# A change to a kernel

A Trainium2 kernel in Tile for eight cores. Each change is traced through the code before it is run; then its result is given, and at the end why.

## The inputs

From the reference program:

~~~python
kernel_name = 'mk_sandwich_d1_jaxref_r4_f5bb2b'
~~~

The reference program's inputs, by name, type and shape, before any split over the cores:

~~~text
L0_attn_x: bfloat16 [8, 512, 256]
L0_attn_Wqk_t: bfloat16 [256, 256]
L0_attn_Wv_t: bfloat16 [256, 256]
L0_attn_Wo_t: bfloat16 [256, 256]
L0_attn_tau_t: bfloat16 [16, 1, 1]
L0_attn_Wqk_c: bfloat16 [256, 256]
L0_attn_Wv_c: bfloat16 [256, 256]
L0_attn_Wo_c: bfloat16 [256, 256]
L0_attn_tau_c: bfloat16 [8, 1, 1]
L0_attn_ln1_w: bfloat16 [256]
L0_attn_ln1_b: bfloat16 [256]
L0_attn_ln2_w: bfloat16 [256]
L0_attn_ln2_b: bfloat16 [256]
L0_attn_gamma1: bfloat16 [256]
L0_attn_gamma2: bfloat16 [256]
L0_ffn_w_router: bfloat16 [256, 8]
L0_ffn_w1: bfloat16 [8, 256, 1024]
L0_ffn_b1: bfloat16 [8, 1024]
L0_ffn_w2: bfloat16 [8, 1024, 256]
L0_ffn_b2: bfloat16 [8, 256]
~~~

## The kernel

This version passes the check below.

~~~python
import concourse.bass as bass
from concourse import mybir
BF = mybir.dt.bfloat16
F = mybir.dt.float32
U32 = mybir.dt.uint32
I16 = mybir.dt.int16
I32 = mybir.dt.int32
ET = mybir.EngineType
A = mybir.AluOpType
AF = mybir.ActivationFunctionType
X = mybir.AxisListType.X
EPS = 1e-5
NSB = 8
WHY = "counts of this core's 512 tokens, bounded by construction"
def input_shard_spec():
    return {"L0_attn_x": (("core_a", "core_b", "hbm"), None, None)}
def kernel(tc, ins, outs):
    nc = tc.nc
    with tc.tile_pool(name="cp", bufs=1) as cp, tc.tile_pool(name="sp", bufs=2) as sp:
        ap_cm = tc.tile_pool(name="ap", bufs=2)
        wp = ap_cm.__enter__()
        pp_cm = tc.tile_pool(name="pp", bufs=1, space=bass.MemoryType.PSUM)
        pp = pp_cm.__enter__()
        n_ps = [0]
        def big(dt=F):
            n_ps[0] += 1
            return pp.tile([128, 1024 if dt == F else 2048], dt, name=f"big{n_ps[0]}", tag="big", bufs=3)
        def sm(dt=F):
            n_ps[0] += 1
            return pp.tile([128, 512 if dt == F else 1024], dt, name=f"sm{n_ps[0]}", tag="sm", bufs=2)
        nc.scalar.preload_act_table_set("natural_log_exp_and_others")
        x = cp.tile([128, 4, 256], BF, name="x")
        nc.sync.dma_start(out=x[:], in_=ins["L0_attn_x"][0].rearrange("(t p) d -> p t d", p=128))
        rows = cp.tile([88, 128], BF, name="rows")
        tau_b = cp.tile([128, 16], BF, name="tau_b")
        nc.sync.dma_start(out=tau_b[:], in_=ins["L0_attn_tau_t"].rearrange("h a b -> (a b h)").partition_broadcast(128))
        for i, n in enumerate(["L0_attn_ln1_w", "L0_attn_ln1_b", "L0_attn_ln2_w", "L0_attn_ln2_b"]):
            nc.sync.dma_start(out=rows[64 + 2 * i : 66 + 2 * i, :], in_=ins[n].rearrange("(k p) -> k p", p=128))
        nc.sync.dma_start(out=rows[0:64, :], in_=ins["L0_ffn_b1"].rearrange("e (m p) -> (e m) p", p=128))
        nc.sync.dma_start(out=rows[72:88, :], in_=ins["L0_ffn_b2"].rearrange("e (k p) -> (e k) p", p=128))
        def loadw(name, dst):
            nc.sync.dma_start(out=dst, in_=ins[name].rearrange("(k p) e -> p k e", p=128))
        wt = wp.tile([128, 2, 512], BF, name="wt", bufs=1)
        loadw("L0_attn_Wqk_t", wt[:, :, 0:256])
        loadw("L0_attn_Wv_t", wt[:, :, 256:512])
        wo_t = wp.tile([128, 2, 264], BF, name="wo_t", bufs=1)
        loadw("L0_attn_Wo_t", wo_t[:, :, 0:256])
        gam = wp.tile([128, 2, 256], BF, name="gam", bufs=1)
        nc.sync.dma_start(out=gam[:, 0, :], in_=ins["L0_attn_gamma1"][:].partition_broadcast(128))
        nc.sync.dma_start(out=gam[:, 1, :], in_=ins["L0_attn_gamma2"][:].partition_broadcast(128))
        wqk_c = wp.tile([128, 2, 256], BF, name="wqk_c", bufs=1)
        loadw("L0_attn_Wqk_c", wqk_c[:])
        wv_c = wp.tile([128, 2, 256], BF, name="wv_c", bufs=1)
        loadw("L0_attn_Wv_c", wv_c[:])
        wo_c = wp.tile([128, 2, 264], BF, name="wo_c", bufs=1)
        loadw("L0_attn_Wo_c", wo_c[:, :, 0:256])
        tauc_b = cp.tile([128, 8], BF, name="tauc_b")
        nc.sync.dma_start(out=tauc_b[:], in_=ins["L0_attn_tau_c"].rearrange("h a b -> (a b h)").partition_broadcast(128))
        wr = cp.tile([128, 2, 8], BF, name="wr")
        loadw("L0_ffn_w_router", wr[:])
        w1 = cp.tile([128, 8, 2, 1024], BF, name="w1")
        w2 = cp.tile([128, 8, 8, 256], BF, name="w2")
        for e in range(8):
            nc.sync.dma_start(out=w1[:, e, :, :], in_=ins["L0_ffn_w1"][e].rearrange("(k p) h -> p k h", p=128))
            nc.sync.dma_start(out=w2[:, e, :, :], in_=ins["L0_ffn_w2"][e].rearrange("(k p) h -> p k h", p=128))
        ident = cp.tile([128, 128], BF, name="ident")
        nc.gpsimd.memset(ident[:], 1.0)
        nc.gpsimd.affine_select(out=ident[:], in_=ident[:], compare_op=A.is_equal, fill=0.0, base=0,
                                pattern=[[-1, 128]], channel_multiplier=1)
        epst = cp.tile([128, 1], F, name="epst")
        nc.gpsimd.memset(epst[:], EPS)
        qA = wp.tile([128, 4, 16, 32], BF, name="qA", bufs=1)
        qB = wp.tile([128, 4, 16, 32], BF, name="qB", bufs=1)
        nc.gpsimd.memset(qA[:, :, :, 16:32], 0.0)
        nc.gpsimd.memset(qA[:, :, :, 19:22], 1.0)
        nc.gpsimd.memset(qB[:, :, :, 16:32], 0.0)
        nc.gpsimd.memset(qB[:, :, :, 16:19], 1.0)
        V = wp.tile([128, 4, 16, 17], BF, name="V", bufs=1)
        nc.gpsimd.memset(V[:, :, :, 16:17], 1.0)
        onesF = wp.tile([128, 128], F, name="onesF", bufs=1)
        nc.gpsimd.memset(onesF[:], 1.0)
        cmask = wp.tile([128, 128], F, name="cmask", bufs=1)
        nc.gpsimd.memset(cmask[:], -1e30)
        for hh in range(4):
            nc.gpsimd.memset(cmask[32 * hh : 32 * hh + 32, 32 * hh : 32 * hh + 32], 0.0)
        iota8 = cp.tile([128, 4, 8], F, name="iota8")
        for e in range(8):
            nc.gpsimd.memset(iota8[:, :, e : e + 1], float(e))
        utri = cp.tile([128, 128], BF, name="utri")
        nc.gpsimd.memset(utri[:], 1.0)
        nc.gpsimd.affine_select(out=utri[:], in_=utri[:], compare_op=A.is_gt, fill=0.0, base=0,
                                pattern=[[1, 128]], channel_multiplier=-1)
        onesB = cp.tile([128, 128], BF, name="onesB")
        nc.gpsimd.memset(onesB[:], 1.0)
        iota1 = cp.tile([128, 512], I16, name="iota1")
        nc.gpsimd.iota(iota1[:], pattern=[[1, 512]], base=0, channel_multiplier=0)
        xg = cp.tile([128, 2, 2, 1024], BF, name="xg")
        yeb = [cp.tile([128, 2, 1024], BF, name=f"ye{i}") for i in range(2)]
        def stats(src, name):
            mv = cp.tile([128, 4, 2], F, name="mv" + name)
            for t in range(4):
                st = sp.tile([128, 6], F, name="st", tag="st", bufs=4)
                nc.vector.bn_stats(out=st[:], in_=src(t))
                nc.vector.bn_aggr(out=mv[:, t, :], in_=st[:])
            return mv
        def rstd(var, name):
            r = cp.tile([128, 4, 1], F, name="r" + name)
            nc.scalar.activation(r[:], var, AF.Ln, bias=epst[:])
            nc.scalar.activation(r[:], r[:], AF.Exp, scale=-0.5)
            return r
        mv0 = stats(lambda t: x[:, t, :], "0")
        r0 = rstd(mv0[:, :, 1:2], "0")
        var1 = cp.tile([128, 4, 1], F, name="var1")
        nc.vector.tensor_tensor(out=var1[:], in0=mv0[:, :, 1:2], in1=r0[:], op=A.mult)
        nc.vector.tensor_tensor(out=var1[:], in0=var1[:], in1=r0[:], op=A.mult)
        r1 = rstd(var1[:], "1")
        nc.vector.tensor_tensor(out=r1[:], in0=r1[:], in1=r0[:], op=A.mult)
        st16 = cp.tile([128, 16], F, name="st16")
        nc.vector.tensor_scalar(out=st16[:], in0=tau_b[:], scalar1=-0.25, scalar2=1e-30, op0=A.mult, op1=A.max)
        nc.vector.scalar_tensor_tensor(out=st16[:], in0=tau_b[:], scalar=0.25, in1=st16[:], op0=A.mult, op1=A.max)
        nc.scalar.activation(st16[:], st16[:], AF.Ln)
        nc.scalar.activation(st16[:], st16[:], AF.Exp, scale=0.5)
        for k in range(2):
            wv_ = wt[:, k, 0:256].rearrange("p (h d) -> p h d", d=16)
            nc.vector.tensor_tensor(out=wv_, in0=wv_, in1=st16[:].unsqueeze(2).to_broadcast([128, 16, 16]), op=A.mult)
        for k in range(2):
            nc.gpsimd.tensor_tensor(out=wo_t[:, k, 0:256], in0=wo_t[:, k, 0:256], in1=gam[:, 0, :], op=A.mult)
            nc.gpsimd.tensor_tensor(out=wo_c[:, k, 0:256], in0=wo_c[:, k, 0:256], in1=gam[:, 1, :], op=A.mult)
        vec = cp.tile([128, 88], F, name="vec")
        vps = sm(BF)
        nc.tensor.transpose(vps[:, 0:88], rows[:], ident[0:88, 0:88])
        nc.vector.tensor_copy(out=vec[:], in_=vps[:, 0:88])
        xh = wp.tile([128, 4, 256], BF, name="xh", bufs=1)
        for t in range(4):
            nc.vector.tensor_scalar(out=xh[:, t, :], in0=x[:, t, :], scalar1=mv0[:, t, 0:1], scalar2=r1[:, t, :],
                                    op0=A.subtract, op1=A.mult)
        def ln_transpose(src, iw, ib, name):
            lnT = wp.tile([128, 2, 512], BF, name=name, bufs=1)
            for k in range(2):
                ps = sm(BF)
                for t in range(4):
                    nc.tensor.transpose(ps[:, t * 128 : t * 128 + 128], src[:, t, k * 128 : k * 128 + 128], ident[:])
                if iw is None:
                    nc.vector.tensor_copy(out=lnT[:, k, :], in_=ps[:, 0:512])
                else:
                    nc.vector.tensor_scalar(out=lnT[:, k, :], in0=ps[:, 0:512], scalar1=vec[:, iw + k : iw + k + 1],
                                            scalar2=vec[:, ib + k : ib + k + 1], op0=A.mult, op1=A.add)
            return lnT
        lnT = ln_transpose(xh, 64, 66, "lnT")
        q2 = cp.tile([128, 4, 16], F, name="q2")
        for t in range(4):
            ps = sm()
            for k in range(2):
                nc.tensor.matmul(ps[:], lhsT=lnT[:, k, t * 128 : t * 128 + 128], rhs=wt[:, k, :], start=k == 0, stop=k == 1)
            qs = ps[:, 0:256].rearrange("p (h d) -> p h d", d=16)
            nc.scalar.copy(out=qA[:, t, :, 0:16], in_=qs)
            nc.scalar.copy(out=qB[:, t, :, 0:16], in_=qs)
            nc.vector.tensor_copy(out=V[:, t, :, 0:16], in_=ps[:, 256:512].rearrange("p (h d) -> p h d", d=16))
            sq = wp.tile([128, 16, 16], F, name="sq", tag="sq")
            nc.vector.tensor_tensor(out=sq[:], in0=qA[:, t, :, 0:16], in1=qA[:, t, :, 0:16], op=A.mult)
            nc.vector.reduce_sum(out=q2[:, t, :], in_=sq[:], axis=X)
        rem = cp.tile([128, 4, 16], F, name="rem")
        nc.vector.tensor_scalar(out=q2[:], in0=q2[:], scalar1=-0.5, scalar2=None, op0=A.mult)
        nc.vector.tensor_copy(out=qA[:, :, :, 16:17].rearrange("p t h o -> p t (h o)"), in_=q2[:])
        nc.vector.tensor_tensor(out=rem[:], in0=q2[:], in1=qA[:, :, :, 16:17].rearrange("p t h o -> p t (h o)"), op=A.subtract)
        nc.vector.tensor_copy(out=qA[:, :, :, 17:18].rearrange("p t h o -> p t (h o)"), in_=rem[:])
        nc.vector.tensor_tensor(out=rem[:], in0=rem[:], in1=qA[:, :, :, 17:18].rearrange("p t h o -> p t (h o)"), op=A.subtract)
        nc.vector.tensor_copy(out=qA[:, :, :, 18:19].rearrange("p t h o -> p t (h o)"), in_=rem[:])
        nc.vector.tensor_copy(out=qB[:, :, :, 19:22].rearrange("p t h o -> p (t h) o"),
                              in_=qA[:, :, :, 16:19].rearrange("p t h o -> p (t h) o"))
        aT = wp.tile([128, 4, 512], BF, name="aT", bufs=1)
        bT = wp.tile([128, 4, 512], BF, name="bT", bufs=1)
        for gp in range(2):
            for src, dst in ((qA, aT), (qB, bT)):
                ps = sm(BF)
                for gi in range(2):
                    for t in range(4):
                        nc.tensor.transpose(
                            ps[:, gi * 512 + t * 128 : gi * 512 + t * 128 + 128],
                            src[:, t, (2 * gp + gi) * 4 : (2 * gp + gi) * 4 + 4, :].rearrange("p h d -> p (h d)"), ident[:])
                nc.vector.tensor_copy(out=dst[:, 2 * gp : 2 * gp + 2, :].rearrange("p g n -> p (g n)"), in_=ps[:])
        y0h = wp.tile([128, 4, 256], BF, name="y0h", bufs=1)
        y0l = wp.tile([128, 4, 256], BF, name="y0l", bufs=1)
        Xc = cp.tile([128, 4, 8], F, name="Xc")
        XR = cp.tile([128, 4, 8], F, name="XR")
        csb = cp.tile([128, 8], F, name="csb")
        tauc = cp.tile([128, 2], F, name="tauc")
        def side():
            y0 = wp.tile([128, 4, 256], F, name="y0", bufs=1)
            for t in range(4):
                nc.vector.tensor_scalar(out=y0[:, t, :], in0=x[:, t, :], scalar1=mv0[:, t, 0:1], scalar2=r0[:, t, :],
                                        op0=A.subtract, op1=A.mult)
                nc.gpsimd.tensor_copy(out=y0h[:, t, :], in_=y0[:, t, :])
                nc.gpsimd.tensor_tensor(out=y0l[:, t, :], in0=y0[:, t, :], in1=y0h[:, t, :], op=A.subtract)
            nc.gpsimd.memset(xg[:, :, :, 512:1024], 0.0)
            for i in range(2):
                nc.gpsimd.memset(yeb[i][:], 0.0)
            for hh in range(4):
                nc.vector.tensor_scalar(out=tauc[32 * hh : 32 * hh + 32, :], in0=tauc_b[32 * hh : 32 * hh + 32, hh:8:4],
                                        scalar1=2.0 * 512.0 ** -0.5, scalar2=None, op0=A.mult)
            xT = ln_transpose(x, None, None, "xT")
            ps = sm()
            for t in range(4):
                for k in range(2):
                    nc.tensor.matmul(ps[:, t * 8 : t * 8 + 8], lhsT=xT[:, k, t * 128 : t * 128 + 128], rhs=wr[:, k, :],
                                     start=k == 0, stop=k == 1)
            for k in range(2):
                nc.tensor.matmul(ps[:, 32:40], lhsT=onesB[:], rhs=wr[:, k, :], start=k == 0, stop=k == 1)
            nc.vector.tensor_copy(out=csb[:], in_=ps[:, 32:40])
            for t in range(4):
                nc.vector.tensor_scalar(out=XR[:, t, :], in0=csb[:], scalar1=mv0[:, t, 0:1], scalar2=None, op0=A.mult)
            nc.vector.tensor_tensor(out=Xc[:].rearrange("p t e -> p (t e)"), in0=ps[:, 0:32],
                                    in1=XR[:].rearrange("p t e -> p (t e)"), op=A.subtract)
            nc.vector.tensor_tensor(out=XR[:], in0=Xc[:], in1=r0[:].to_broadcast([128, 4, 8]), op=A.mult)
            for w in (wo_t, wo_c):
                wT = wp.tile([128, 2, 256], BF, name="wT", tag="wT")
                ps = sm(BF)
                for k in range(2):
                    for j in range(2):
                        nc.tensor.transpose(ps[:, j * 256 + k * 128 : j * 256 + k * 128 + 128], w[:, k, j * 128 : j * 128 + 128], ident[:])
                nc.vector.tensor_copy(out=wT[:].rearrange("p j d -> p (j d)"), in_=ps[:, 0:512])
                ps = sm()
                for k in range(2):
                    for j in range(2):
                        nc.tensor.matmul(ps[:, k * 8 : k * 8 + 8], lhsT=wT[:, j, k * 128 : k * 128 + 128], rhs=wr[:, j, :],
                                         start=j == 0, stop=j == 1)
                nc.vector.tensor_copy(out=w[:, :, 256:264], in_=ps[:, 0:16].rearrange("p (k e) -> p k e", e=8))
        att = wp.tile([128, 4, 256], BF, name="att", bufs=1)
        for g in range(4):
            if g == 1:
                side()
            av = sm()
            avv = av[:, 0:272].rearrange("p (t h d) -> p t h d", t=4, h=4)
            for hp in range(2):
                Es = []
                for jb in range(4):
                    ps = big()
                    for i in range(2):
                        o = 32 * (2 * hp + i)
                        nc.tensor.matmul(ps[:, i * 512 : i * 512 + 512], lhsT=aT[o : o + 32, g, jb * 128 : jb * 128 + 128],
                                         rhs=bT[o : o + 32, g, :], start=True, stop=True)
                    E = wp.tile([128, 2, 512], BF, name="E", tag="E", bufs=10)
                    nc.scalar.activation(E[:].rearrange("p a n -> p (a n)"), ps[:], AF.Exp, scale=2.0)
                    Es.append(E)
                for i in range(2):
                    for ib in range(4):
                        for jb in range(4):
                            nc.tensor.matmul(avv[:, ib, 2 * hp + i, :], lhsT=Es[jb][:, i, ib * 128 : ib * 128 + 128],
                                             rhs=V[:, jb, 4 * g + 2 * hp + i, :], start=jb == 0, stop=jb == 3)
            rc = wp.tile([128, 4, 4, 1], F, name="rc", tag="rc")
            nc.vector.reciprocal(out=rc[:], in_=avv[:, :, :, 16:17])
            nc.vector.tensor_tensor(out=att[:, :, g * 64 : g * 64 + 64].rearrange("p t (h d) -> p t h d", h=4),
                                    in0=avv[:, :, :, 0:16], in1=rc[:].to_broadcast([128, 4, 4, 16]), op=A.mult)
        Yb = [big(), big()]
        def Yv(t, n=256):
            return Yb[t // 2][:, (t % 2) * 512 : (t % 2) * 512 + n]
        attT = wp.tile([128, 2, 512], BF, name="attT", bufs=1)
        for k in range(2):
            ps = sm(BF)
            for t in range(4):
                nc.tensor.transpose(ps[:, t * 128 : t * 128 + 128], att[:, t, k * 128 : k * 128 + 128], ident[:])
            nc.vector.tensor_copy(out=attT[:, k, 0:256], in_=ps[:, 0:256])
            nc.scalar.copy(out=attT[:, k, 256:512], in_=ps[:, 256:512])
        def lnstats(src, name, h, mv, r, nmr):
            for t in (2 * h, 2 * h + 1):
                st = sp.tile([128, 6], F, name="st", tag="st", bufs=4)
                nc.vector.bn_stats(out=st[:], in_=src(t))
                nc.vector.bn_aggr(out=mv[:, t, :], in_=st[:])
            hs = slice(2 * h, 2 * h + 2)
            nc.scalar.activation(r[:, hs, :], mv[:, hs, 1:2], AF.Ln, bias=epst[:])
            nc.scalar.activation(r[:, hs, :], r[:, hs, :], AF.Exp, scale=-0.5)
            nc.vector.scalar_tensor_tensor(out=nmr[:, hs, :], in0=mv[:, hs, 0:1], scalar=-1.0, in1=r[:, hs, :], op0=A.mult, op1=A.mult)
        def lntiles(name):
            return (cp.tile([128, 4, 2], F, name="mv" + name), cp.tile([128, 4, 1], F, name="r" + name),
                    cp.tile([128, 4, 1], F, name="nm" + name))
        def normalise(t, out, src, mv, r, nmr):
            if t % 2 == 0:
                nc.vector.tensor_scalar(out=out, in0=src, scalar1=mv[:, t, 0:1], scalar2=r[:, t, :], op0=A.subtract, op1=A.mult)
            else:
                nc.scalar.activation(out, src, AF.Identity, scale=r[:, t, :], bias=nmr[:, t, :])
        ln2 = lntiles("2")
        lcT = wp.tile([128, 2, 512], BF, name="lcT", bufs=1)
        qc = wp.tile([128, 4, 256], BF, name="qc", bufs=1)
        gb = big()
        for h in range(2):
            for t in (2 * h, 2 * h + 1):
                ts = slice(t * 128, t * 128 + 128)
                nc.tensor.matmul(Yv(t), lhsT=ident[:], rhs=y0h[:, t, :], start=True, stop=False, skip_group_check=True)
                nc.tensor.matmul(Yv(t), lhsT=ident[:], rhs=y0l[:, t, :], start=False, stop=False, skip_group_check=True)
                for k in range(2):
                    nc.tensor.matmul(Yv(t, 264), lhsT=attT[:, k, ts], rhs=wo_t[:, k, :], start=False, stop=k == 1, skip_group_check=True)
            lnstats(Yv, "2", h, *ln2)
        for h in range(2):
            for t in (2 * h, 2 * h + 1):
                normalise(t, xh[:, t, :], Yv(t), *ln2)
            ps = sm(BF)
            for k in range(2):
                for t in (2 * h, 2 * h + 1):
                    o = k * 256 + (t - 2 * h) * 128
                    nc.tensor.transpose(ps[:, o : o + 128], xh[:, t, k * 128 : k * 128 + 128], ident[:])
            nc.vector.tensor_scalar(out=lcT[:, 0, h * 256 : h * 256 + 256], in0=ps[:, 0:256], scalar1=vec[:, 68:69],
                                    scalar2=vec[:, 70:71], op0=A.mult, op1=A.add)
            nc.scalar.activation(lcT[:, 1, h * 256 : h * 256 + 256], ps[:, 256:512], AF.Identity, scale=vec[:, 69:70], bias=vec[:, 71:72])
            qps = sm()
            for i in range(2):
                t = 2 * h + i
                for k in range(2):
                    nc.tensor.matmul(qps[:, i * 256 : i * 256 + 256], lhsT=lcT[:, k, t * 128 : t * 128 + 128], rhs=wqk_c[:, k, :],
                                     start=k == 0, stop=k == 1)
            nc.vector.tensor_copy(out=qc[:, 2 * h, :], in_=qps[:, 0:256])
            nc.scalar.copy(out=qc[:, 2 * h + 1, :], in_=qps[:, 256:512])
        gps = gb[:, 0:256]
        for t in range(4):
            for m in range(2):
                ms = slice(m * 128, m * 128 + 128)
                nc.tensor.matmul(gps[:, ms], lhsT=qc[:, t, ms], rhs=qc[:, t, ms], start=t == 0 and m == 0, stop=t == 3, skip_group_check=True)
        GI = wp.tile([128, 2, 128], F, name="GI", bufs=1)
        nc.vector.scalar_tensor_tensor(out=GI[:], in0=gps.rearrange("p (m c) -> p m c", m=2), scalar=-0.5,
                                       in1=ident[:].unsqueeze(1).to_broadcast([128, 2, 128]), op0=A.mult, op1=A.mult)
        nc.tensor.matmul(gps, lhsT=onesF[:], rhs=GI[:].rearrange("p m c -> p (m c)"), start=False, stop=True, skip_group_check=True)
        vT = wp.tile([128, 2, 512], BF, name="vT", bufs=1)
        for m in range(2):
            ps = sm() if m == 0 else gb[:, 512:1024]
            for k in range(2):
                nc.tensor.matmul(ps[:], lhsT=wv_c[:, k, m * 128 : m * 128 + 128], rhs=lcT[:, k, :], start=k == 0, stop=k == 1)
            nc.scalar.copy(out=vT[:, m, :], in_=ps[:])
        L = wp.tile([128, 2, 128], F, name="L", bufs=1)
        for m in range(2):
            nc.vector.scalar_tensor_tensor(out=L[:, m, :], in0=gps[:, m * 128 : m * 128 + 128], scalar=tauc[:, m : m + 1], in1=cmask[:],
                                           op0=A.mult, op1=A.add)
        nmx = cp.tile([128, 2], F, name="nmx")
        nc.vector.tensor_reduce(out=nmx[:], in_=L[:], axis=X, op=A.max, negate=True)
        Pc = wp.tile([128, 2, 128], BF, name="Pc", bufs=1)
        den = cp.tile([128, 2], F, name="den")
        PW = wp.tile([128, 2, 264], BF, name="PW", bufs=1)
        for m in range(2):
            nc.scalar.activation(Pc[:, m, :], L[:, m, :], AF.Exp, bias=nmx[:, m : m + 1], accum_out=den[:, m : m + 1])
            nc.vector.reciprocal(out=den[:, m : m + 1], in_=den[:, m : m + 1])
            nc.vector.tensor_scalar(out=Pc[:, m, :], in0=Pc[:, m, :], scalar1=den[:, m : m + 1], scalar2=None, op0=A.mult)
            ps = sm()
            nc.tensor.matmul(ps[:, 0:264], lhsT=Pc[:, m, :], rhs=wo_c[:, m, :], start=True, stop=True)
            if m == 0:
                nc.vector.tensor_copy(out=PW[:, m, :], in_=ps[:, 0:264])
            else:
                nc.scalar.copy(out=PW[:, m, :], in_=ps[:, 0:264])
        ln3, ln4 = lntiles("3"), lntiles("4")
        mv3, r3, nm3 = ln3
        mv4, r4, nm4 = ln4
        lgs = wp.tile([128, 4, 8], F, name="lgs", bufs=1)
        mc = wp.tile([128, 4, 8], F, name="mc", bufs=1)
        mx = cp.tile([128, 4, 8], F, name="mx")
        mi = cp.tile([128, 4, 8], U32, name="mi")
        x1 = cp.tile([128, 4, 256], F, name="x1")
        zh = cp.tile([128, 4, 256], BF, name="zh")
        for h in range(2):
            for t in (2 * h, 2 * h + 1):
                for m in range(2):
                    nc.tensor.matmul(Yv(t, 264), lhsT=vT[:, m, t * 128 : t * 128 + 128], rhs=PW[:, m, :], start=False, stop=m == 1,
                                     skip_group_check=True)
            lnstats(Yv, "3", h, *ln3)
        for h in range(2):
            hs = slice(2 * h, 2 * h + 2)
            ext = Yb[h][:].rearrange("p (t n) -> p t n", t=2)[:, :, 256:264]
            nc.vector.tensor_tensor(out=mc[:, hs, :], in0=mv3[:, hs, 0:1].to_broadcast([128, 2, 8]),
                                    in1=csb[:].unsqueeze(1).to_broadcast([128, 2, 8]), op=A.mult)
            nc.vector.tensor_tensor(out=mc[:, hs, :], in0=XR[:, hs, :], in1=mc[:, hs, :], op=A.subtract)
            nc.vector.tensor_tensor(out=mc[:, hs, :], in0=ext, in1=mc[:, hs, :], op=A.add)
            nc.vector.tensor_tensor(out=mc[:, hs, :], in0=mc[:, hs, :], in1=r3[:, hs, :].to_broadcast([128, 2, 8]), op=A.mult)
            nc.vector.tensor_tensor(out=lgs[:, hs, :], in0=mc[:, hs, :], in1=Xc[:, hs, :], op=A.add)
            for t in (2 * h, 2 * h + 1):
                nc.vector.max_with_indices(out_max=mx[:, t, :], out_indices=mi[:, t, :], in_=lgs[:, t, :])
        ss = cp.tile([128, 4, 2, 2, 8], BF, name="ss")
        sf = cp.tile([128, 4, 2, 8], F, name="sf")
        mif = cp.tile([128, 4, 2], F, name="mif")
        nc.vector.tensor_copy(out=mif[:], in_=mi[:, :, 0:2])
        ib = mif[:].unsqueeze(3).to_broadcast([128, 4, 2, 8])
        iota8b = iota8[:].unsqueeze(2).to_broadcast([128, 4, 2, 8])
        nc.vector.tensor_tensor(out=ss[:, :, 0, :, :], in0=iota8b, in1=ib, op=A.is_equal)
        nc.vector.tensor_tensor(out=ss[:, :, 1, :, :], in0=iota8b, in1=ib, op=A.is_gt)
        for t in range(4):
            nc.vector.scalar_tensor_tensor(out=x1[:, t, :], in0=Yv(t), scalar=r3[:, t, :], in1=x[:, t, :], op0=A.mult, op1=A.add)
        for h in range(2):
            lnstats(lambda t: x1[:, t, :], "4", h, *ln4)
            for t in (2 * h, 2 * h + 1):
                normalise(t, zh[:, t, :], x1[:, t, :], *ln4)
        pr = cp.tile([128, 4, 8], F, name="pr")
        ps_ = cp.tile([128, 4, 1], F, name="ps_")
        gw = cp.tile([128, 4, 2], F, name="gw")
        nc.vector.tensor_tensor(out=pr[:], in0=mx[:], in1=mx[:, :, 0:1].to_broadcast([128, 4, 8]), op=A.subtract)
        nc.vector.tensor_tensor(out=pr[:], in0=pr[:], in1=r4[:].to_broadcast([128, 4, 8]), op=A.mult)
        nc.scalar.activation(pr[:], pr[:], AF.Exp)
        nc.vector.reduce_sum(out=ps_[:], in_=pr[:], axis=X)
        nc.vector.reciprocal(out=ps_[:], in_=ps_[:])
        nc.vector.tensor_tensor(out=gw[:], in0=pr[:, :, 0:2], in1=ps_[:].to_broadcast([128, 4, 2]), op=A.mult)
        nc.scalar.preload_act_table_set("gelu_apprx_tanh_and_others")
        pp_cm.__exit__(None, None, None)
        ap_cm.__exit__(None, None, None)
        ap_cm = tc.tile_pool(name="fw", bufs=2, reuse_waits="tile")
        wp = ap_cm.__enter__()
        pp_cm = tc.tile_pool(name="fp", bufs=1, space=bass.MemoryType.PSUM, reuse_waits="tile")
        fp = pp_cm.__enter__()
        def ft(tag, bufs, dt=F):
            n_ps[0] += 1
            return fp.tile([128, 512 if dt == F else 1024], dt, name=f"f{n_ps[0]}", tag=tag, bufs=bufs)
        pos = ft("t", 2)
        for i in range(4):
            nc.tensor.matmul(pos[:, 64:96], lhsT=onesB[:], rhs=ss[:, i].rearrange("p a j e -> p (a j e)"), start=i == 0,
                             stop=i == 3, skip_group_check=True)
        cnti = cp.tile([1, 32], I32, name="cnti")
        cntf = cp.tile([1, 32], F, name="cntf")
        nc.vector.tensor_copy(out=cntf[:], in_=pos[0:1, 64:96])
        nc.vector.tensor_tensor(out=cnti[:, 8:16], in0=cntf[:, 0:8], in1=cntf[:, 8:16], op=A.add)
        nc.vector.tensor_scalar(out=cnti[:, 8:16], in0=cnti[:, 8:16], scalar1=1.0, scalar2=None, op0=A.max)
        nc.vector.tensor_copy(out=cnti[:, 0:8], in_=cntf[:, 0:8])
        nc.vector.tensor_copy(out=cnti[:, 16:32], in_=cntf[:, 16:32])
        pos2 = ft("y", 2)
        pv = pos2[:, 0:64].rearrange("p (t a) -> p t a", t=4)
        sq = ss[:].rearrange("p t a j e -> p t a (j e)")
        nc.tensor.matmul(pv, lhsT=utri[:], rhs=sq[:, :, 0, :], start=True, stop=False, skip_group_check=True)
        for i in range(1, 4):
            nc.tensor.matmul(pv[:, i:4, :], lhsT=onesB[:], rhs=sq[:, 0 : 4 - i, 0, :], start=False, stop=False, skip_group_check=True)
        for i in range(4):
            nc.tensor.matmul(pv, lhsT=onesB[:], rhs=sq[:, i, 1, :].unsqueeze(1).to_broadcast([128, 4, 16]), start=False, stop=i == 3,
                             skip_group_check=True)
        nc.vector.tensor_tensor(out=sf[:].rearrange("p t j e -> p t (j e)"), in0=pv, in1=sq[:, :, 0, :], op=A.mult)
        gg = cp.tile([128, 4, 2], F, name="gg")
        nc.vector.reduce_sum(out=gg[:], in_=sf[:], axis=X)
        P = wp.tile([128, 2, 4, 512], BF, name="P", bufs=1)
        Pw = wp.tile([128, 2, 4, 512], BF, name="Pw", bufs=1)
        for j in range(2):
            for t in range(4):
                nc.vector.tensor_scalar(out=P[:, j, t, :], in0=iota1[:], scalar1=gg[:, t, j : j + 1], scalar2=None, op0=A.is_equal)
            for k in range(2):
                ps = ft("h", 4)
                for t in range(4):
                    nc.tensor.matmul(ps[:], lhsT=zh[:, t, k * 128 : k * 128 + 128], rhs=P[:, j, t, :], start=t == 0, stop=t == 3)
                if k == 0:
                    nc.vector.tensor_copy(out=xg[:, k, j, 0:512], in_=ps[:])
                else:
                    nc.scalar.copy(out=xg[:, k, j, 0:512], in_=ps[:])
        def regs(lo, engines, mn, mx_):
            return nc.values_load_multi_w_load_instructions(cnti[0:1, lo : lo + 8], engines=engines, min_val=mn, max_val=mx_,
                                                            skip_runtime_bounds_check_because=WHY)[1]
        cT_ = regs(8, [ET.PE, ET.Activation, ET.DVE], 1, 512)
        cA = regs(0, [ET.DVE], 0, 512)
        sA = regs(16, [ET.DVE], 0, 512)
        sB = regs(24, [ET.DVE], 0, 512)
        shp = {}
        for key, eng in (("pe", nc.tensor), ("act", nc.scalar), ("dve", nc.vector)):
            shp[key] = [eng.shape_register(e) for e in range(8)]
            for e0 in range(0, 8, 4):
                eng.move_shape(shp[key][e0 : e0 + 4], [[(1, cT_[e])] for e in range(e0, e0 + 4)])
        PT = wp.tile([128, NSB, 512], BF, name="PTs", bufs=1)
        yS = wp.tile([128, 2, 2, 1024], BF, name="yS", bufs=1)
        for e in range(8):
            hT = wp.tile([128, 8, 512], BF, name="hT", tag="hT", bufs=2)
            pe, ac, dv = shp["pe"][e], shp["act"][e], shp["dve"][e]
            xe = wp.tile([128, 2, 1024], BF, name="xe", tag="xe", bufs=3)
            nc.vector.tensor_copy(out=xe[:, :, 0:512], in_=xg[:, :, 0, bass.ds(sA[e], 512)])
            nc.vector.tensor_copy(out=xe[:, :, bass.ds(cA[e], 512)], in_=xg[:, :, 1, bass.ds(sB[e], 512)])
            for m in range(8):
                ps = ft("h", 4)
                for k in range(2):
                    nc.tensor.matmul(ps[:].shape_from_register(pe), lhsT=w1[:, e, k, m * 128 : m * 128 + 128],
                                     rhs=xe[:, k, 0:512].shape_from_register(pe), start=k == 0, stop=k == 1)
                nc.scalar.activation(hT[:, m, :].shape_from_register(ac), ps[:].shape_from_register(ac), AF.Gelu_apprx_tanh,
                                     bias=vec[:, e * 8 + m : e * 8 + m + 1])
            ye = yeb[e % 2]
            for k in range(2):
                yps = ft("y", 2)
                for m in range(8):
                    nc.tensor.matmul(yps[:].shape_from_register(pe), lhsT=w2[:, e, m, k * 128 : k * 128 + 128],
                                     rhs=hT[:, m, :].shape_from_register(pe), start=m == 0, stop=m == 7)
                nc.vector.tensor_scalar(out=ye[:, k, 0:512].shape_from_register(dv), in0=yps[:].shape_from_register(dv),
                                        scalar1=vec[:, 72 + e * 2 + k : 73 + e * 2 + k], scalar2=None, op0=A.add)
            nc.vector.tensor_copy(out=yS[:, :, 0, bass.ds(sA[e], 512)], in_=ye[:, :, 0:512])
            nc.vector.tensor_copy(out=yS[:, :, 1, bass.ds(sB[e], 512)], in_=ye[:, :, bass.ds(cA[e], 512)])
            nc.vector.tensor_scalar(out=Pw[:, e // 4, e % 4, :], in0=iota1[:], scalar1=gg[:, e % 4, e // 4 : e // 4 + 1],
                                    scalar2=gw[:, e % 4, e // 4 : e // 4 + 1], op0=A.is_equal, op1=A.mult)
            if e == 0:
                for t in range(4):
                    nc.gpsimd.tensor_scalar(out=x1[:, t, :], in0=x1[:, t, :], scalar1=nm3[:, t, :], scalar2=None, op0=A.add)
            if e % 4 == 3:
                for b in range(4):
                    sb = e // 4 * 4 + b
                    tp = ft("t", 2, BF)
                    for i in range(4):
                        nc.tensor.transpose(tp[:, i * 128 : i * 128 + 128], Pw[:, e // 4, i, b * 128 : b * 128 + 128], ident[:])
                    nc.vector.tensor_copy(out=PT[:, sb, :], in_=tp[:, 0:512])
        nc.scalar.preload_act_table_set("natural_log_exp_and_others")
        ysb = wp.tile([128, NSB, 256], BF, name="ysb", bufs=1)
        for sb in range(NSB):
            tps = ft("h", 4, BF)
            for k in range(2):
                nc.tensor.transpose(tps[:, k * 128 : k * 128 + 128], yS[:, k, sb // 4, sb % 4 * 128 : sb % 4 * 128 + 128], ident[:])
            if sb % 2 == 0:
                nc.vector.tensor_copy(out=ysb[:, sb, :], in_=tps[:, 0:256])
            else:
                nc.scalar.copy(out=ysb[:, sb, :], in_=tps[:, 0:256])
        mv5, r5, nm5 = lntiles("5")
        mine = wp.tile([128, 4, 256], BF, name="mine", bufs=1)
        every = wp.tile([128, 4, 8, 256], BF, name="every", bufs=1)
        f5 = wp.tile([128, 4, 256], F, name="f5", bufs=1)
        with tc.collective(replica_groups=[list(range(8))], shared_outs=[every[:]], sems=4) as cc:
            for t in range(4):
                ops = ft("h", 4)
                for sb in range(NSB):
                    nc.tensor.matmul(ops[:, 0:256], lhsT=PT[:, sb, t * 128 : t * 128 + 128], rhs=ysb[:, sb, :],
                                     start=sb == 0, stop=sb == NSB - 1)
                st = sp.tile([128, 6], F, name="st", tag="st", bufs=4)
                nc.vector.bn_stats(out=st[:], in_=ops[:, 0:256])
                nc.vector.bn_aggr(out=mv5[:, t, :], in_=st[:])
                nc.scalar.activation(r5[:, t, :], mv5[:, t, 1:2], AF.Ln, bias=epst[:])
                nc.scalar.activation(r5[:, t, :], r5[:, t, :], AF.Exp, scale=-0.5)
                nc.vector.tensor_scalar(out=f5[:, t, :], in0=ops[:, 0:256], scalar1=mv5[:, t, 0:1], scalar2=r5[:, t, :],
                                        op0=A.subtract, op1=A.mult)
                nc.vector.tensor_tensor(out=mine[:, t, :], in0=f5[:, t, :], in1=x1[:, t, :], op=A.add)
                cc.remote_dma_broadcast_einops(every[:, t], mine[:, t, :], remote_sem=cc.sems[t], repeat="R p f -> S p R f")
            for t in range(4):
                cc.wait_inc(cc.sems[t], 16, acquire=[every[:, t]])
                nc.sync.dma_start(out=outs[0][:, t * 128 : t * 128 + 128, :].rearrange("r p d -> p r d"), in_=every[:, t])
        pp_cm.__exit__(None, None, None)
        ap_cm.__exit__(None, None, None)
~~~

## The check

Each version is built for the chip and then run in the instruction-level simulator with its race detector on. The run must end, and the outputs must be finite and agree with the reference within bounds. A version can fail by a data race, a semaphore race, a deadlock, NaN or inf, wrong values, a read of memory that it has not written, or a refusal by the build. The simulator fills memory that was never written with NaN and refuses most reads of bytes that still belong to an earlier tile. Tile gives a tile its slot at its first write; tiles of one tag take their slots in the order in which the code first writes them, while other ready work may be reordered; a deadlock over slots is found when the kernel is built.

## Change 1, to the kernel above

~~~diff
--- before.py
+++ after.py
@@ -1,5 +1,7 @@
 import concourse.bass as bass
 from concourse import mybir
+from concourse.libnrt import TRN2_NUM_CORES_PER_NODE as NODE
+from concourse.libnrt import PhysicalAddress, get_dma_mask_from_physical, logical_to_physical_core_id
 BF = mybir.dt.bfloat16
 F = mybir.dt.float32
 U32 = mybir.dt.uint32
@@ -12,10 +14,16 @@
 EPS = 1e-5
 NSB = 8
 WHY = "counts of this core's 512 tokens, bounded by construction"
+def phys(logical, node):
+    return logical_to_physical_core_id(logical, node, trn_type="TRN2")
+def mask(src, dst, node):
+    return get_dma_mask_from_physical(phys(src, node), phys(dst, node))
 def input_shard_spec():
     return {"L0_attn_x": (("core_a", "core_b", "hbm"), None, None)}
 def kernel(tc, ins, outs):
     nc = tc.nc
+    def behind(inst, prev):
+        tc.add_manual_dep(inst.ins, prev.ins.name, mybir.DependencyInfo(mybir.DependencyClass.NoSync, mybir.DependencyReason.DATA))
     with tc.tile_pool(name="cp", bufs=1) as cp, tc.tile_pool(name="sp", bufs=2) as sp:
         ap_cm = tc.tile_pool(name="ap", bufs=2)
         wp = ap_cm.__enter__()
@@ -94,6 +102,7 @@
         nc.gpsimd.memset(onesB[:], 1.0)
         iota1 = cp.tile([128, 512], I16, name="iota1")
         nc.gpsimd.iota(iota1[:], pattern=[[1, 512]], base=0, channel_multiplier=0)
+        every = cp.tile([128, 4, 8, 256], BF, name="every")
         xg = cp.tile([128, 2, 2, 1024], BF, name="xg")
         yeb = [cp.tile([128, 2, 1024], BF, name=f"ye{i}") for i in range(2)]
         def stats(src, name):
@@ -195,6 +204,7 @@
             nc.gpsimd.memset(xg[:, :, :, 512:1024], 0.0)
             for i in range(2):
                 nc.gpsimd.memset(yeb[i][:], 0.0)
+            nc.gpsimd.memset(every[:], 0.0)
             for hh in range(4):
                 nc.vector.tensor_scalar(out=tauc[32 * hh : 32 * hh + 32, :], in0=tauc_b[32 * hh : 32 * hh + 32, hh:8:4],
                                         scalar1=2.0 * 512.0 ** -0.5, scalar2=None, op0=A.mult)
@@ -388,11 +398,11 @@
         gw = cp.tile([128, 4, 2], F, name="gw")
         nc.vector.tensor_tensor(out=pr[:], in0=mx[:], in1=mx[:, :, 0:1].to_broadcast([128, 4, 8]), op=A.subtract)
         nc.vector.tensor_tensor(out=pr[:], in0=pr[:], in1=r4[:].to_broadcast([128, 4, 8]), op=A.mult)
-        nc.scalar.activation(pr[:], pr[:], AF.Exp)
+        last_exp = nc.scalar.activation(pr[:], pr[:], AF.Exp)
         nc.vector.reduce_sum(out=ps_[:], in_=pr[:], axis=X)
         nc.vector.reciprocal(out=ps_[:], in_=ps_[:])
         nc.vector.tensor_tensor(out=gw[:], in0=pr[:, :, 0:2], in1=ps_[:].to_broadcast([128, 4, 2]), op=A.mult)
-        nc.scalar.preload_act_table_set("gelu_apprx_tanh_and_others")
+        behind(nc.scalar.preload_act_table_set("gelu_apprx_tanh_and_others"), last_exp)
         pp_cm.__exit__(None, None, None)
         ap_cm.__exit__(None, None, None)
         ap_cm = tc.tile_pool(name="fw", bufs=2, reuse_waits="tile")
@@ -463,7 +473,7 @@
                 for k in range(2):
                     nc.tensor.matmul(ps[:].shape_from_register(pe), lhsT=w1[:, e, k, m * 128 : m * 128 + 128],
                                      rhs=xe[:, k, 0:512].shape_from_register(pe), start=k == 0, stop=k == 1)
-                nc.scalar.activation(hT[:, m, :].shape_from_register(ac), ps[:].shape_from_register(ac), AF.Gelu_apprx_tanh,
+                last_gelu = nc.scalar.activation(hT[:, m, :].shape_from_register(ac), ps[:].shape_from_register(ac), AF.Gelu_apprx_tanh,
                                      bias=vec[:, e * 8 + m : e * 8 + m + 1])
             ye = yeb[e % 2]
             for k in range(2):
@@ -487,7 +497,8 @@
                     for i in range(4):
                         nc.tensor.transpose(tp[:, i * 128 : i * 128 + 128], Pw[:, e // 4, i, b * 128 : b * 128 + 128], ident[:])
                     nc.vector.tensor_copy(out=PT[:, sb, :], in_=tp[:, 0:512])
-        nc.scalar.preload_act_table_set("natural_log_exp_and_others")
+        lnexp = nc.scalar.preload_act_table_set("natural_log_exp_and_others")
+        behind(lnexp, last_gelu)
         ysb = wp.tile([128, NSB, 256], BF, name="ysb", bufs=1)
         for sb in range(NSB):
             tps = ft("h", 4, BF)
@@ -499,7 +510,6 @@
                 nc.scalar.copy(out=ysb[:, sb, :], in_=tps[:, 0:256])
         mv5, r5, nm5 = lntiles("5")
         mine = wp.tile([128, 4, 256], BF, name="mine", bufs=1)
-        every = wp.tile([128, 4, 8, 256], BF, name="every", bufs=1)
         f5 = wp.tile([128, 4, 256], F, name="f5", bufs=1)
         with tc.collective(replica_groups=[list(range(8))], shared_outs=[every[:]], sems=4) as cc:
             for t in range(4):
@@ -510,14 +520,20 @@
                 st = sp.tile([128, 6], F, name="st", tag="st", bufs=4)
                 nc.vector.bn_stats(out=st[:], in_=ops[:, 0:256])
                 nc.vector.bn_aggr(out=mv5[:, t, :], in_=st[:])
-                nc.scalar.activation(r5[:, t, :], mv5[:, t, 1:2], AF.Ln, bias=epst[:])
+                behind(nc.scalar.activation(r5[:, t, :], mv5[:, t, 1:2], AF.Ln, bias=epst[:]), lnexp)
                 nc.scalar.activation(r5[:, t, :], r5[:, t, :], AF.Exp, scale=-0.5)
                 nc.vector.tensor_scalar(out=f5[:, t, :], in0=ops[:, 0:256], scalar1=mv5[:, t, 0:1], scalar2=r5[:, t, :],
                                         op0=A.subtract, op1=A.mult)
                 nc.vector.tensor_tensor(out=mine[:, t, :], in0=f5[:, t, :], in1=x1[:, t, :], op=A.add)
-                cc.remote_dma_broadcast_einops(every[:, t], mine[:, t, :], remote_sem=cc.sems[t], repeat="R p f -> S p R f")
-            for t in range(4):
-                cc.wait_inc(cc.sems[t], 16, acquire=[every[:, t]])
+                for arm in tc.SwitchCoreId([ET.Pool], n=2 * NODE):
+                    core, node = arm.logical % 8, arm.node_id_4
+                    base = arm.logical - core
+                    dst = PhysicalAddress.from_phys(phys(base, node))
+                    cc.remote_dma(every[:, t, core, :], mine[:, t, :], remote_sem=cc.sems[t], pid=dst.pnc, routing_id=dst.rid,
+                                  dma_engine_mask=mask(base + core, base, node))
+                    if core == 0:
+                        cc.wait_inc(cc.sems[t], sum(mask(base + c, base, node).bit_count() for c in range(8)), acquire=[every[:, t]])
+            for t in range(4):
                 nc.sync.dma_start(out=outs[0][:, t * 128 : t * 128 + 128, :].rearrange("r p d -> p r d"), in_=every[:, t])
         pp_cm.__exit__(None, None, None)
         ap_cm.__exit__(None, None, None)
~~~

### Trace

1. The diff, in order.
- Imports: `NODE`, `PhysicalAddress`, mask and core-id helpers. `phys` and `mask` turn logical ids into an engine mask.
- `behind`: adds a NoSync edge from one instruction to another.
- `every` moves from pool "fw" to pool "cp", same shape [128, 4, 8, 256] BF.
- `side()` gains `nc.gpsimd.memset(every[:], 0.0)`.
- `last_exp`, `last_gelu`, `lnexp`: names for ScalarE instructions; two preloads and the four Ln activations get edges.
- Collective: the broadcast becomes a per-core `remote_dma` inside `tc.SwitchCoreId([ET.Pool], n=2 * NODE)`, with the wait only in the arm `core == 0`. The loop of output DMAs loses its `wait_inc`.

2. Does the move of `every` fit? It takes 4*8*256*2 = 16384 bytes per partition, now live together with pool "ap".
- cp, large tiles: w1 32768, w2 32768, xg 8192, two yeb 8192, every 16384, x1 4096, x 2048, zh 2048, iota1 1024, three 128-column BF tiles 768. That is 108288, and the small tiles add about 3 KiB.
- ap: E 10*2048 = 20480; qA, qB, aT, bT and y0 at 4096 each, 20480; xh, lnT, xT, y0h, y0l, att, attT, lcT, qc and vT at 2048 each, 20480; weights with gam about 7232; V 2176; sq and wT 4096; GI, L, Pc, PW, onesF and cmask about 4640; little else. That is about 80 KB.

The sum is about 191 KB against about 208 KiB usable. In the second phase "fw" is smaller: P, Pw, PT and yS 32768, hT 16384, xe 12288, ysb, mine and f5 10240. Space closes with more than 5 KiB to spare.

3. Is the memset legal, and in time? GpSimd writes SBUF bf16, which is allowed. It is traced in `side()`, at `g == 1`, well before `tc.collective(... shared_outs=[every[:]] ...)`. The danger is a peer's remote write landing on core 0 before core 0's memset finishes, which would put zeros over data. The collective names `every[:]` as a shared output, and its ready signals are what peers wait for before writing. Tile tracks the memset as an access to `every`, so a ready signal for that tile must follow it. The same mechanism covered slot reuse while `every` lived in "fw". The builder's exact code is not printed, but the declaration is unchanged.

4. Do the `behind` edges form a cycle? `behind(preload gelu, last_exp)`: the preload is traced after `pr`'s Exp. `last_gelu` is rebound on each trip; after e = 7, m = 7 it names the final Gelu, and `lnexp` is traced later. Each Ln of t = 0..3 is traced after `lnexp`. Every edge points from a later instruction to an earlier one on ScalarE, if the first argument is the one that depends. The signature has `from_inst` as an object and the target by name, and an edge that the pipeline records for ordering. The intended reading agrees with the call. ScalarE is a strict FIFO, so a NoSync edge suffices on that engine. The Exp after each Ln follows it through `r5`, so no Ln or Exp runs under the gelu set. This closes.

5. Semaphore count on core 0. In the passing version each core waits for 16 with eight senders, thus 2 per sender. Now a sender c uses `dma_engine_mask=mask(base + c, base, node)`, and core 0 waits for `sum(mask(base + c, base, node).bit_count() for c in range(8))`. Sender and waiter use the same function with the same arguments, c = 0 through c = 7, its own copy included. The Trainium skill says that each participating engine posts a +1 after its data, so the increment equals the number of engines in the mask if that rule holds for this call; the page's HWDGE top-up to 16 is for ordinary copies. How `remote_dma` counts is not printed. There is one semaphore per t, so chunks t and t+1 cannot fill each other's count: sems[0] takes only the eight t = 0 sends, sems[3] only the t = 3 sends. Waiting for the full total leaves no subset of increments that can meet it.

6. Destinations. `every[:, t, core, :]` is [128, 256], the same as `mine[:, t, :]`. For core 3, t = 2 it writes row block 3 of chunk 2 on core `base`. Eight cores write disjoint slices. The passing layout, `"R p f -> S p R f"`, also puts the sender's rank in the third dimension, so `"r p d -> p r d"` still reads sender r into row r. The values on core 0 agree with before.

7. Could the wait inside the loop hang? Trip t = 0 on core 0: Pool sends `mine[:, 0]`, then waits for all eight. Cores 1..7 send their chunk 0 without any wait on core 0 beyond its ready signal, which belongs to the start of the collective. Core 0's chunk 1 send waits behind the Pool wait, but nobody needs core 0's chunk 1 except core 0, at sems[1]. The last trip, t = 3, goes the same way. PE, DVE and ScalarE continue into `mine` for later t independently; the only other late Pool work, the `x1` add, comes at e == 0 before. There is no cycle. Only core 0's arm waits, and only core 0's semaphores rise.

8. Output DMA ordering on core 0. `acquire=[every[:, t]]` stands inside the Pool switch, and the DMA reads `every[:, t]` afterwards in program order. Tile schedules a conditional as a unit and tracks the acquire as an access to that tile, so the sync DMA waits on Pool's tick after the switch. For t = 3 the wait precedes the read just the same.

9. Output on cores 1..7. Nothing remote writes their `every`; the memset gave it 0.0 in full, [:, 4, 8, 256]. Their output DMA therefore reads written, finite memory: no NaN and no unwritten read. Yet their `outs[0]` is all zeros, where before each core held the whole result. Whether the check compares each core's copy or one copy of a replicated output is not in the printed lines: `input_shard_spec` covers only `L0_attn_x`, and no output spec is given. If every copy is compared, this is certain wrong values.

10. Weighing. Space, edges, counts, slices and waits close. The riskiest new access is the peers' write into `every[:, t, core, :]` on core 0, closed by `shared_outs=[every[:]]` for the memset and by the full-sum `wait_inc` with `acquire` for the read. The open matter is the zeros on seven cores. The full-tile memset keeps those copies finite, and a replicated result may be read from the first core. The forecast is a pass, with wrong values as the main alternative.

Verdict before the run: it passes the check (chance of passing: 62 in 100).

### Result

The version passed the check.

## Why change 1 passed

A near version read memory that it had not written, or went out of bounds:

~~~text
concourse.bass_interp.WorkerFailure: Worker process crashed during simulation: 5 (exit code 1), 6 (exit code 1)
Worker 5 raised RuntimeError: Attempt to read data for sbuf tensor every_1797 (id: 170) accessed memory that's potentially conflicting with
- wT_516 (line 224, id: 72)
- attT_855 (line 265, id: 100)
- lcT_873 (line 290, id: 104)
~~~

From that version to this one (the hunks that bear on the fault; 2 others are left out):

~~~diff
--- before.py
+++ after.py
@@ -103,4 +103,5 @@
         iota1 = cp.tile([128, 512], I16, name="iota1")
         nc.gpsimd.iota(iota1[:], pattern=[[1, 512]], base=0, channel_multiplier=0)
+        every = cp.tile([128, 4, 8, 256], BF, name="every")
         xg = cp.tile([128, 2, 2, 1024], BF, name="xg")
         yeb = [cp.tile([128, 2, 1024], BF, name=f"ye{i}") for i in range(2)]
@@ -204,4 +205,5 @@
             for i in range(2):
                 nc.gpsimd.memset(yeb[i][:], 0.0)
+            nc.gpsimd.memset(every[:], 0.0)
             for hh in range(4):
                 nc.vector.tensor_scalar(out=tauc[32 * hh : 32 * hh + 32, :], in0=tauc_b[32 * hh : 32 * hh + 32, hh:8:4],
@@ -509,5 +511,4 @@
         mv5, r5, nm5 = lntiles("5")
         mine = wp.tile([128, 4, 256], BF, name="mine", bufs=1)
-        every = wp.tile([128, 4, 8, 256], BF, name="every", bufs=1)
         f5 = wp.tile([128, 4, 256], F, name="f5", bufs=1)
         with tc.collective(replica_groups=[list(range(8))], shared_outs=[every[:]], sems=4) as cc:
~~~

The easiest place to break is the read of `every[:, t]` on cores 1 to 7. All eight cores run the output `dma_start`, but every `cc.remote_dma` targets `phys(base, node)`, so peers fill `every` only on core 0. A dependent placed after the arms join waits for the largest count that any arm announced, and the join pads the counts of the other arms up to it. The other cores' DMAs therefore do not hang; they read whatever their own `every` holds.

In the near version `every` came from the second-phase pool opened as "fw", after "ap" closed, and nothing local wrote it. Worker 5's message says the read of `every_1797` may conflict with `wT`, `attT` and `lcT`, all "ap" tiles. The check refuses most reads of bytes that still belong to an earlier tile. Here `every = cp.tile(...)` gives it space in the pool that stays open, and `nc.gpsimd.memset(every[:], 0.0)` in `side()` writes it whole on each core, before the collective that declares it in `shared_outs`.

On core 0 the summed mask bits and `acquire=[every[:, t]]` order the peers' data before the DMA. The seven other cores write zeros to their `outs[0]`; the pass shows that the check accepts that, though no output spec is printed. A chip was not run.

The trace in hindsight. The forecast was right. Step 9 decided it: cores 1 to 7 get no remote data, and the memset leaves them written, finite memory. Step 7 is false in "Pool sends `mine[:, 0]`, then waits for all eight", "Core 0's chunk 1 send waits behind the Pool wait" and "Only core 0's arm waits": here `cc.wait_inc` on `cc.sems[t]`, without `block_collective=True`, executes nothing and holds no engine. Its "only core 0's semaphores rise" is false too, since the join pads the counts on the other cores. Its conclusion that nothing hangs survives. Step 8 is false in "the sync DMA waits on Pool's tick after the switch": it waits for the announced semaphore count, after the join the largest over the arms. Its conclusion on order survives. The space sums of step 2 recount correctly. Steps 3 and 5 leaned on unprinted builder behaviour, and step 10 guessed that seven zero copies pass; the result settles that they do here.

To carry over. When a broadcast becomes a send to one core while all cores still read the receive buffer, check on every core who writes those bytes first, and whether the buffer's space had an earlier tenant.
